# A change to a kernel

A Trainium2 kernel in raw Bass for eight cores. Each change is traced through the code before it is run; then its result is given, and at the end why.

## The inputs

From the reference program:

~~~python
kernel_name = 'mk_decoder_postln_d2_seqx_r8_21abf2'
~~~

The reference program's inputs, by name, type and shape, before any split over the cores:

~~~text
x: float32 [2, 512, 128]
ctx_768: float32 [2, 77, 96]
mask_1x1xSxS2_bk0: bool [1, 1, 512, 77]
L0_attn_ln_g: float32 [128]
L0_attn_ln_b: float32 [128]
L0_attn_Wq: float32 [128, 128]
L0_attn_bq: float32 [128]
L0_attn_Wk: float32 [128, 128]
L0_attn_bk: float32 [128]
L0_attn_Wv: float32 [128, 128]
L0_attn_bv: float32 [128]
L0_attn_Wo: float32 [128, 128]
L0_attn_bo: float32 [128]
L0_xattn_ln_gamma: float32 [128]
L0_xattn_ln_beta: float32 [128]
L0_xattn_Wq: float32 [128, 1024]
L0_xattn_Wkv: float32 [96, 2048]
L0_xattn_Wo: float32 [1024, 128]
L0_xattn_bo: float32 [128]
L0_ffn_shared_w1: float32 [512, 128]
L0_ffn_shared_b1: float32 [512]
L0_ffn_shared_w2: float32 [128, 512]
L0_ffn_shared_b2: float32 [128]
L0_ffn_router_w: float32 [8, 128]
L0_ffn_router_b: float32 [8]
L0_ffn_spec_w1: float32 [8, 512, 128]
L0_ffn_spec_b1: float32 [8, 512]
L0_ffn_spec_w2: float32 [8, 128, 512]
L0_ffn_spec_b2: float32 [8, 128]
L1_attn_ln_w: float32 [128]
L1_attn_ln_b: float32 [128]
L1_attn_Wq: float32 [128, 128]
L1_attn_Wk: float32 [128, 128]
L1_attn_Wv: float32 [128, 256]
L1_attn_Wb: float32 [128, 4]
L1_attn_o_norm_w: float32 [64]
L1_attn_Wo: float32 [256, 128]
L1_xattn_Wq: float32 [128, 128]
L1_xattn_bq: float32 [128]
L1_xattn_Wk: float32 [96, 128]
L1_xattn_bk: float32 [128]
L1_xattn_Wv: float32 [96, 128]
L1_xattn_bv: float32 [128]
L1_xattn_Wo: float32 [128, 128]
L1_xattn_bo: float32 [128]
L1_xattn_ln_gamma: float32 [128]
L1_xattn_ln_beta: float32 [128]
L1_ffn_gate_w: float32 [8, 128]
L1_ffn_expert_gate: float32 [8, 352, 128]
L1_ffn_expert_up: float32 [8, 352, 128]
L1_ffn_expert_down: float32 [8, 128, 352]
L1_ffn_shared_gate: float32 [352, 128]
L1_ffn_shared_up: float32 [352, 128]
L1_ffn_shared_down: float32 [128, 352]
~~~

## The kernel

This version passes the check below. Parts that the changes do not touch are left out, as marked.

~~~python
import numpy as np
import concourse.bass as bass
from concourse import mybir
from contextlib import ExitStack
FP = mybir.dt.float32
U32 = mybir.dt.uint32
I32 = mybir.dt.int32
U8 = mybir.dt.uint8
F16 = mybir.dt.float16
BF16 = mybir.dt.bfloat16
ALU = mybir.AluOpType
ACT = mybir.ActivationFunctionType
AX = mybir.AxisListType
CORES = 8
P = 128
B, S, D = 2, 512, 128
HT = S // P
OT = HT - 1
# ... lines 19 to 25 left out
E = 8
NE = E + 1
F0 = 512
C0 = F0 // P
# ... lines 30 to 32 left out
GH, GK, GV = 4, 32, 64
# ... lines 34 to 48 left out
W = (28, 2, 4, 14, 8, 22, 4, 1, 19, 3, 3, 12, 8, 3, 17, 3, 0, 5, 2, 0, 3, 2, 4, 4, 3)
XS, WS, HS = 2.0 ** 10, 2.0 ** 6, 2.0 ** 4
PASSES = ((0, 0), (0, 1), (1, 0))
# ... lines 52 to 71 left out
def program(nc, a):
    ctx = ExitStack()
    with ctx:
# ... lines 75 to 78 left out
        ps = ctx.enter_context(nc.psum_tensor("ps", [P, 8, 512], FP))
        ident = sb("ident", [P, P])
# ... lines 81 to 94 left out
        cw = cwf[:, :].bitcast(F16).rearrange("p (s e f) -> p s e f", s=2, e=NE)
# ... lines 96 to 109 left out
        xT = sb("xT", [P, S])
        res = sb("res", [P, HT, D])
        pre = sb("pre", [P, HT, D])
        bn6 = sb("bn6", [P, B * HT, 6])
        bn2 = sb("bn2", [P, B * HT, 2])
        rt = sb("rt", [P, 3, 64])
# ... lines 116 to 118 left out
        comb = sb("comb", [P, HT, E])
# ... lines 120 to 161 left out
        hp = cut(2 * 2 * C0 * 512 // 2).bitcast(F16).rearrange("p (a s c n) -> p a s c n", a=2, s=2, n=512)
# ... lines 163 to 179 left out
        xs = cut(S).bitcast(F16).rearrange("p (s n) -> p s n", s=2)
# ... lines 181 to 201 left out
        f_xs = flat[:, 3072:3072 + P].bitcast(F16).rearrange("p (s n) -> p s n", s=2)
        c_stage = [flat[:, 2 * F0 * k:2 * F0 * (k + 1)] for k in range(4)] + [f_stage[:, k, 0:2 * F0] for k in range(FSLOTS)]
        sems = {}
        def s(name):
            if name not in sems:
                sems[name] = sem(name)
            return sems[name]
        LOADS = [("x", res[:, :, :], a["x"].rearrange("(t p) d -> p t d", p=P)),
                 ("x_oth", a_oth, a["x_oth"].rearrange("(t p) d -> p t d", p=P)),
                 ("ident", ident[:, :], a["ident"]),
# ... lines 212 to 236 left out
        def need(eng, *names):
            for n in names:
                if n in LATER_NAMES:
                    eng.wait_ge(s("in_later"), 16 * len(LATER))
                elif n in BEHIND_NAMES:
                    eng.wait_ge(s("in_behind"), 16 * len(BEHIND))
                else:
# ... lines 244 to 250 stand in the diff
        def unit(u):
            o = UH * CTX * (u % 2)
            return b_s[:, u // 2 % 3, o:o + UH * CTX].rearrange("p (h k) -> p h k", k=CTX)
        def vT(p, k):
            o = XW * p + P * (k - p)
            return b_vT[:, o:o + P]
        def per_head(u, at):
            o = at + UH * (u % 6)
# ... lines 259 to 277 left out
        def r_l(which):
            return sm[:, 64:64 + RTILES[which] * E].rearrange("p (t e) -> p t e", e=E)
        def r_e(which):
            return sm[:, 160:160 + RTILES[which] * E].rearrange("p (t e) -> p t e", e=E)
# ... lines 282 to 286 left out
        k_sq, k_inv, k_root = (rt[:, k, 0:NM] for k in range(3))
        q_sq = rt[:, 1, 48:48 + GH]
        K_SQ, K_ROOT = rt[0:CTX, 1, 32:33], rt[0:CTX, 1, 36:37]
        V_ONE, Y_ONE = rt[:, 0, 32:33], rt[:, 0, 36:37]
# ... lines 291 to 296 left out
        def _(sp):
            for name, dst, src in LOADS:
                sp.dma_start(dst, src).then_inc(s("in_" + name), 16)
            for e in range(NE):
                sp.dma_start(c_stage[e], a["cw"][:, e, :]).then_inc(s("in_stage%d" % e), 16)
                if e == EARLY - 1:
                    for name, dst, src in BEHIND:
                        sp.dma_start(dst, src).then_inc(s("in_behind"), 16)
                if e == NE - 1:
                    for name, dst, src in LATER:
                        sp.dma_start(dst, src).then_inc(s("in_later"), 16)
            for e in range(NE):
# ... lines 309 to 314 left out
            sp.dma_start(a["out"], res[:, OT, :]).then_inc(s("stored"), 16)
            sp.wait_ge(s("stored"), 16)
        @block.gpsimd
        def _(pool):
# ... lines 319 to 324 left out
            roots = [0]
            def root(n, v, y, rows=P):
                pool.wait_ge(s("v_ready"), roots[0] + 1)
                roots[0] += 1
                nc.gpsimd.tensor_tensor(y, v, minus_half[0:rows, 0:1].to_broadcast([rows, n]), ALU.pow).then_inc(
                    s("v_root"), 1)
            def weigh(u):
                pool.wait_ge(s("b_rs"), u + 1)
                nc.gpsimd.tensor_tensor(unit(u), unit(u), per_head(u, B_RS).unsqueeze(2).to_broadcast([P, UH, CTX]),
                                        ALU.mult).then_inc(s("b_prob"), 1)
            for at in range(2):
# ... lines 336 to 343 stand in the diff
            nc.gpsimd.memset(d_L, 0.0)
            nc.gpsimd.memset(e_kT[:, EP:EK * P], 0.0).then_inc(s("d_zero"), 1)
            pool.wait_ge(s("d_pair"), 2)
            nc.gpsimd.tensor_tensor(k_root, k_sq, plus_half[:, 0:1].to_broadcast([P, NM]), ALU.pow).then_inc(
# ... lines 348 to 366 left out
            for n, (k0, k1) in enumerate(VG):
# ... lines 368 to 370 left out
            def f_low_part(e):
                pool.wait_ge(s("f_scaled"), e - BY_DVE_F + 1)
                nc.gpsimd.tensor_tensor(fw[:, 1, e, :], f_stage[:, e % FSLOTS, :], fw[:, 0, e, :],
                                        ALU.subtract).then_inc(s("f_split_pool"), 1)
            for e in range(BY_DVE_F, NE - 1):
                f_low_part(e)
            root(GH, rt[:, 0, 0:GH], rt[:, 2, 0:GH])
            root(1, V_ONE, Y_ONE)
            root(1, V_ONE, Y_ONE)
            f_low_part(NE - 1)
            root(1, V_ONE, Y_ONE)
            root(1, V_ONE, Y_ONE)
            for g in range(NE - 1):
                pool.wait_ge(s("f_high"), g + 1)
                nc.gpsimd.tensor_tensor(f_hp[:, g % FS, 1], f_hid[:, g % FS], f_hp[:, g % FS, 0],
                                        ALU.subtract).then_inc(s("f_low"), 1)
            root(1, V_ONE, Y_ONE)
        @block.scalar
        def _(act):
            def turn(use, g=None, b=None, dst=None, w=S):
                act.wait_ge(s("turned"), use + 1)
                kw = {}
                if g:
                    kw["scale"] = col(g)
                if b:
                    kw["bias"] = col(b)
                nc.scalar.activation(xT[:, 0:w] if dst is None else dst, ps[:, TURN_BANK[use], 0:w], ACT.Identity,
                                     **kw).then_inc(s("xT_ready"), 1)
            def high_c(e):
                act.wait_ge(s("in_stage%d" % e), 16)
                nc.scalar.activation(cw[:, 0, e, :], c_stage[e], ACT.Copy, scale=WS).then_inc(
                    s("c_whigh"), 1)
            def high_f(e):
                act.wait_ge(s("in_stage%d" % (len(c_stage) - FSLOTS + e % FSLOTS)), 16 * (e // FSLOTS + 2))
                nc.scalar.activation(fw[:, 0, e, :], f_stage[:, e % FSLOTS, :], ACT.Copy, scale=WS).then_inc(
                    s("f_whigh"), 1)
            def scale_f(e):
                act.wait_ge(s("f_whigh"), e + 1)
                stage = f_stage[:, e % FSLOTS, :]
                nc.scalar.activation(stage, stage, ACT.Copy, scale=WS).then_inc(s("f_scaled"), 1)
# ... lines 411 to 420 left out
            nc.scalar.activation(a_th, ps[:, 4, :], ACT.Tanh, scale=0.5 * 8.0 ** -0.5).then_inc(s("a_th"), 1)
# ... lines 422 to 432 left out
            for g in range(2):
                act.wait_ge(s("b_fold_ps"), B_FOLD["qT"] + g + 1)
                nc.scalar.activation(b_qT[:, 4 * g:4 * g + 4, :], ps[:, g, :].rearrange("p (c n) -> p c n", c=4),
                                     ACT.Copy).then_inc(s("b_fold"), 1)
            high_c(0)
            for g in range(2):
                act.wait_ge(s("b_fold_ps"), B_FOLD["vT"] + g + 1)
                for k in range(2):
                    q = slice(XD * k, XD * k + XD)
                    ins = nc.scalar.activation(
                        b_vT.rearrange("p (c n) -> p c n", n=XZ)[q, 4 * g:4 * g + 4, CTX * k:CTX * k + CTX],
                        ps[q, (4, 7)[g], 0:4 * CTX].rearrange("p (c n) -> p c n", c=4), ACT.Copy)
                ins.then_inc(s("b_fold"), 1)
            def b_keys(g):
# ... lines 447 to 449 left out
                nc.scalar.activation(b_z[:, o:o + n], ps[:, g, 0:n], ACT.Copy, scale=XD ** -0.5).then_inc(s("b_fold"), 1)
            def b_out_values(g):
                n = min(4, XK - 4 * g)
                act.wait_ge(s("b_fold_ps"), B_FOLD["vo"] + g + 1)
                nc.scalar.activation(b_vo[:, 4 * g:4 * g + n, :],
                                     ps[:, (3, 5, 4)[g], 0:P * n].rearrange("p (c n) -> p c n", c=n),
                                     ACT.Copy).then_inc(s("b_fold"), 1)
# ... lines 457 to 465 left out
            turn(X, "x_g", "x_b")
            for e in range(1, 3):
                high_c(e)
            for i in range(NI):
                u = i - LAG
                t = u // 2
                if 0 <= u < UNITS:
                    for k0, k1 in ([(0, 4)] if u % 2 == 0 else [(8, XK)]):
                        act.wait_ge(s("b_turn_ps"), 3 * t + (1 if k0 == 0 else 3))
                        nc.scalar.activation(b_pT[:, k0:k1, :],
                                             ps[:, 4, 0:P * (k1 - k0)].rearrange("p (c n) -> p c n", n=P),
                                             ACT.Copy).then_inc(s("b_pT_act"), 1)
                if 1 <= i <= UNITS:
                    b_exp(i - 1)
                if i == 1:
                    for g in (1, 2):
# ... lines 482 to 496 stand in the diff
                if g >= 2:
                    act.wait_ge(s("c_y"), g - 1)
                for c in range(C0 + 1):
                    if c < C0:
                        if g >= 2:
                            act.wait_ge(s("c_low"), C0 * (g - 2) + c + 1)
                        act.wait_ge(s("c_h_ps"), C0 * g + c + 1)
                        nc.scalar.activation(hid[:, g % 2, c, :], ps[:, c, :], ACT.Gelu_apprx_tanh,
                                             bias=fb1[:, g, c:c + 1], scale=1.0 / (XS * WS)).then_inc(s("c_h"), 1)
                    if c >= 1:
                        act.wait_ge(s("c_h"), C0 * g + c)
                        nc.scalar.activation(hp[:, g % 2, 0, c - 1, :], hid[:, g % 2, c - 1, :], ACT.Copy,
                                             scale=HS).then_inc(s("c_high"), 1)
                if g == 0:
                    act.wait_ge(s("r_gap"), 1)
                    r_gap = sm[:, 300:300 + HT]
                    nc.scalar.activation(r_gap, r_gap, ACT.Tanh, scale=0.5).then_inc(s("r_tanh"), 1)
                if g == 1:
                    act.wait_ge(s("c_combT_ps"), 1)
                    nc.scalar.activation(combT[:, :], ps[0:E, 6, :], ACT.Copy, scale=WS * HS).then_inc(
# ... lines 517 to 525 left out
            turn(G, "d_g", "d_b")
# ... lines 527 to 531 left out
            nc.scalar.activation(beta.rearrange("p (b t h) -> p b t h", b=2, t=2), keys[:, :, :, GH * GK:KB], ACT.Tanh,
                                 scale=0.5).then_inc(s("d_tanh"), 1)
# ... lines 534 to 536 left out
            nc.scalar.activation(d_T[:, 0, 2 * P:S], ps[:, 6, 0:2 * P], ACT.Copy).then_inc(s("d_turn"), 1)
            act.wait_ge(s("d_q_ps"), 1)
            nc.scalar.activation(d_raw[:, HT, :], ps[:, 6, 3 * P:S], ACT.Silu).then_inc(s("d_silu"), 1)
# ... lines 540 to 542 left out
            nc.scalar.activation(d_T[:, 2, P * OT:S], ps[:, 7, 3 * P:S], ACT.Copy).then_inc(s("d_turn"), 1)
            nc.scalar.activation(d_r[:, :, :, GV:96], d_kq[:, 0:HT], ACT.Copy)
# ... lines 545 to 548 left out
            for w in range(2):
                nc.scalar.activation(d_L.rearrange("p (h t) i -> p h t i", h=GH)[:, :, :, CH * w + HB:CH * w + CH],
                                     ps[:, 0:GH, :].rearrange("p h (t j) -> p h t j", t=HT)[:, :, :, HB:CH],
                                     ACT.Copy, scale=low_par[:, w:w + 1]).then_inc(s("d_lower"), 1)
# ... lines 553 to 556 left out
            nc.scalar.activation(d_P, ps[:, 0:GH, P * OT + 2 * CH:P * OT + 3 * CH], ACT.Copy).then_inc(s("d_pt"), 1)
            act.wait_ge(s("e_side_ps"), 1)
            nc.scalar.activation(e_k1[:, :], ps[:, 7, 256:256 + CTX], ACT.Copy).then_inc(s("e_side"), 1)
            for n, (k0, k1) in enumerate(VG):
                act.wait_ge(s("e_side_ps"), n + 2)
                nc.scalar.activation(e_vb[:, k0:k1, :],
                                     ps[:, 4 + n % 2, 0:144 * (k1 - k0)].rearrange("p (k n) -> p k n", n=144),
                                     ACT.Copy).then_inc(s("e_side"), 1)
            act.wait_ge(s("d_root"), 1)
            act.wait_ge(s("d_vsilu"), 1)
            for t in range(HT):
                for h in range(GH):
                    ins = nc.scalar.activation(d_r[:, t, h, 0:GV], d_v[:, t, h, :], ACT.Copy,
                                               scale=k_root[:, GH * t + h:GH * t + h + 1])
                ins.then_inc(s("d_r"), 1)
            def first(t):
                act.wait_ge(s("d_first_ps"), t + 1)
                nc.scalar.activation(d_vb[:, t, :], ps[:, t, 0:GH * 96], ACT.Copy).then_inc(s("d_first_act"), 1)
            def taken(t):
                act.wait_ge(s("d_taken_ps"), t + 1)
                nc.scalar.activation(d_g[:, t, :], ps[:, R2_BANK[t], 0:GH * 96], ACT.Copy).then_inc(s("d_taken_act"), 1)
            def solved(t):
                act.wait_ge(s("d_uw_ps"), t + 1)
                nc.scalar.activation(d_uw[:, t].rearrange("p h w -> p (h w)"), ps[:, t, 0:GH * 96],
                                     ACT.Copy).then_inc(s("d_uw"), 1)
            def transition(n):
                act.wait_ge(s("d_mt"), n)
                nc.scalar.activation(d_m[:, n, :], ps[:, (n + 1) % 2, 384:384 + GK], ACT.Copy, scale=-1.0).then_inc(
# ... lines 585 to 594 left out
            first(3)
# ... lines 596 to 605 left out
            nc.scalar.activation(d_wo, ps[:, OT, 0:GH * 96].rearrange("p (h w) -> p h w", h=GH)[:, :, GV:96],
                                 ACT.Copy).then_inc(s("d_uw"), 1)
# ... lines 608 to 610 left out
            nc.scalar.activation(d_wT, ps[:, OT, 0:P], ACT.Copy).then_inc(s("d_wT"), 1)
# ... lines 612 to 622 left out
            nc.scalar.activation(d_oT, ps[:, 5, 0:2 * P].rearrange("p (w n) -> p w n", w=2), ACT.Copy).then_inc(
# ... lines 624 to 626 left out
            turn(EX, w=P)
            act.wait_ge(s("e_qt_ps"), 1)
            nc.scalar.activation(z[:, 0, :], ps[:, 1, 0:P], ACT.Square, accum_out=rt[:, 0, 48:49]).then_inc(s("e_qsq"), 1)
            act.wait_ge(s("e_q_ps"), 1)
            nc.scalar.activation(e_q, ps[:, 2, 0:P], ACT.Copy).then_inc(s("e_q"), 1)
            for k in range(0, EK, 4):
                w = min(4, EK - k)
                act.wait_ge(s("e_sc"), k // 4 + 1)
                nc.scalar.activation(e_pT[:, k:k + w, :].rearrange("p k n -> p (k n)"), ps[:, 3 + k // 4, 0:P * w],
                                     ACT.Exp).then_inc(s("e_exp"), 1)
# ... lines 637 to 643 stand in the diff
                    act.wait_ge(s("f_y"), g - FS + 1)
                nc.scalar.activation(f_hp[:, g % FS, 0], f_hid[:, g % FS], ACT.Copy).then_inc(s("f_high"), 1)
            for g in range(NE):
                if g >= FS:
                    act.wait_ge(s("f_low"), g - FS + 1)
                act.wait_ge(s("f_gate_ps"), g + 1)
                nc.scalar.activation(f_hid[:, g % FS].rearrange("p c n -> p (c n)"), ps[:, 2 + 2 * (g % 2), 0:C1 * P],
                                     ACT.Silu, scale=1.0 / (XS * WS)).then_inc(s("f_silu"), 1)
                if g == 0:
                    act.wait_ge(s("r_shift"), 1)
                    nc.scalar.activation(r_e(1), r_e(1), ACT.Tanh, scale=0.5).then_inc(s("r_tanh"), 1)
                if g >= 1:
                    f_high(g - 1)
            f_high(NE - 1)
        @block.vector
        def _(dve):
            done = [0]
            def link(ins, between=None):
                done[0] += 1
                ins.then_inc(s("dve_chain"), 1)
                at = done[0]
                if between:
                    between()
                dve.wait_ge(s("dve_chain"), at)
            def inv_sqrt(v, y, w, between=None):
                link(nc.vector.tensor_scalar(y.bitcast(I32), v.bitcast(I32), -0.5, MAGIC, ALU.mult, ALU.add))
                link(nc.vector.tensor_tensor(w, y, y, ALU.mult))
                link(nc.vector.scalar_tensor_tensor(w, w, 0.375 ** 0.5, v, ALU.mult, ALU.mult))
                link(nc.vector.scalar_tensor_tensor(w, w, -1.25 / 0.375 ** 0.5, w, ALU.add, ALU.mult))
                link(nc.vector.scalar_tensor_tensor(y, w, 1.875, y, ALU.add, ALU.mult))
                if between:
                    between()
                link(nc.vector.tensor_tensor(w, y, y, ALU.mult))
# ... lines 677 to 689 stand in the diff
                nc.vector.tensor_scalar(part, v, guard, 0.375 ** 0.5, op, ALU.mult)
                link(nc.vector.tensor_scalar(V, v, guard, None, op))
                link(nc.vector.tensor_scalar(y.bitcast(I32), V.bitcast(I32), -0.5, MAGIC, ALU.mult, ALU.add))
                link(nc.vector.tensor_scalar(w, y, y, part, ALU.mult, ALU.mult))
                link(nc.vector.scalar_tensor_tensor(w, w, -1.25 / 0.375 ** 0.5, w, ALU.add, ALU.mult))
# ... lines 695 to 698 left out
            def stats(src, t0, t1, at=0):
                for t in range(t0, t1):
                    ins = nc.vector.bn_stats(bn6[:, at + t, :], src[:, t, :])
                return ins
            def means(t0, t1):
                for t in range(t0, t1):
                    ins = nc.vector.bn_aggr(bn2[:, t, :], bn6[:, t, :])
                link(ins)
            def apply(src, dst, y, t0=0, t1=HT, at=0, tell=False):
                for t in range(t0, t1):
                    ins = nc.vector.tensor_scalar(dst[:, t, :], src[:, t, :], bn2[:, at + t, 0:1], y[:, t - t0:t - t0 + 1],
                                                  ALU.subtract, ALU.mult)
                    if tell:
# ... lines 712 to 732 stand in the diff
                inv_sqrt(v, y, w)
                apply(src, dst2, y[:, HT:2 * HT], tell=True)
                link(apply(src, dst, y))
            def rowb(n, k):
                return row(n).unsqueeze(1).to_broadcast([P, k, ROFF[n][1]])
            def shift(bank):
                L, Ex, m = r_l(1), r_e(1), sm[:, 300:301]
                dve.wait_ge(s("r_logit"), 2)
                link(nc.vector.tensor_copy(L, ps[:, bank, 0:E].rearrange("p (t e) -> p t e", e=E)))
                link(nc.vector.tensor_reduce(m, L, AX.X, ALU.max))
                nc.vector.tensor_tensor(Ex, L, m.unsqueeze(2).to_broadcast([P, 1, E]),
                                        ALU.subtract).then_inc(s("r_shift"), 1)
# ... lines 745 to 751 left out
            def which_ones(n, L, between=None):
                top, at = r_top(n), sm[:, 352:352 + n * E].rearrange("p (t e) -> p t e", e=E)
                for t in range(n):
                    ins = nc.vector.max_index(idx[:, t, :], top[:, t, :], L[:, t, :])
                link(ins, between)
                link(nc.vector.tensor_copy(at, idx[:, 0:n, :]))
                return at
            def place(which, at):
                n = RTILES[which]
# ... lines 761 to 763 left out
                for k in range(2):
                    ins = nc.vector.tensor_tensor(hit[k], iota, at[:, :, k:k + 1].to_broadcast([P, n, E]), ALU.is_equal)
# ... lines 766 to 769 left out
                nc.vector.tensor_tensor(comb[:, 0:n, :], hit[0], hit[1], ALU.add).then_inc(s("r_comb"), 1)
                dve.wait_ge(s("r_comb"), which + 1)
            r_gap = sm[:, 300:300 + HT]
            def gap(bank):
                L, top = r_l(0), r_top(HT)
                dve.wait_ge(s("r_logit"), 1)
                link(nc.vector.tensor_tensor(L, ps[:, bank, 0:HT * E].rearrange("p (t e) -> p t e", e=E),
                                             rowb("f_rb", HT), ALU.add))
                likeliest(HT, L)
                nc.vector.tensor_tensor(r_gap, top[:, :, 0], top[:, :, 1], ALU.subtract).then_inc(s("r_gap"), 1)
            def route_by_gap():
                at = which_ones(HT, r_l(0))
# ... lines 782 to 786 left out
            def route(eps, beside):
# ... lines 788 to 792 left out
                at = which_ones(1, L, beside[0])
# ... lines 794 to 813 left out
            nc.vector.tensor_scalar(v[:, 0:HT], bn2[:, 0:HT, 1], EPS, None, ALU.add).then_inc(s("v_ready"), 1)
# ... lines 815 to 817 left out
            nc.vector.tensor_scalar(v[:, HT:], bn2[:, HT:, 1], EPS, None, ALU.add).then_inc(s("v_ready"), 1)
            roots[0] = 2
            dve.wait_ge(s("v_root"), 1)
            apply(res, z, y, tell=True)
            dve.wait_ge(s("v_root"), 2)
            link(apply(a_oth, a_zo, y[:, HT:], at=HT))
            dve.wait_ge(s("z_ready"), HT)
            nc.vector.tensor_tensor(a_zo, z[:, :, :], a_zo, ALU.subtract).then_inc(s("z_ready"), HT)
# ... lines 826 to 829 left out
            nc.vector.scalar_tensor_tensor(pre[:, :, :], res[:, :, :], 2.0, rowb("a_bo", HT), ALU.mult, ALU.add)
# ... lines 831 to 837 left out
            nc.vector.tensor_copy(ident_b[:, :], ident[:, :])
            nc.vector.tensor_scalar(mask_b[:, :, :], mask_b[:, :, :], 1.0, 1e30, ALU.subtract, ALU.mult).then_inc(
                s("b_mask"), 1)
            dve.wait_ge(s("a_y"), 1)
            nc.vector.tensor_tensor(pre[:, :, :], ps[:, 5, :].rearrange("p (t d) -> p t d", t=HT),
                                    pre[:, :, :], ALU.add).then_inc(s("a_yadd"), 1)
            dve.wait_ge(s("a_yadd"), 1)
            norm_twice(pre, res, z)
            link(nc.vector.tensor_tensor(pre[:, :, :], res[:, :, :], rowb("x_bo", HT), ALU.add))
            def split_c(e):
                c_high_done(dve, e)
                nc.vector.scalar_tensor_tensor(cw[:, 1, e, :], c_stage[e], WS, cw[:, 0, e, :], ALU.mult,
                                               ALU.subtract).then_inc(s("c_split"), 1)
            def b_add(t):
                dve.wait_ge(s("b_y"), t + 1)
                nc.vector.tensor_tensor(pre[:, t, :], ps[:, Y_BANK[t], 0:128], pre[:, t, :], ALU.add).then_inc(
# ... lines 854 to 856 left out
            for i in range(NI):
# ... lines 858 to 863 left out
                if i < UNITS:
                    dve.wait_ge(s("b_sc"), i + 1)
                    nc.vector.tensor_reduce(per_head(i, B_MAX).rearrange("p (b j) -> p b j", b=2), score_ps(i), AX.X,
# ... lines 867 to 869 left out
                if 1 <= i <= UNITS:
                    dve.wait_ge(s("b_exp"), i)
                    link(nc.vector.tensor_reduce(per_head(i - 1, B_SUM), unit(i - 1), AX.X, ALU.add))
                    nc.vector.reciprocal(per_head(i - 1, B_RS), per_head(i - 1, B_SUM)).then_inc(s("b_rs"), 1)
                if u >= 2 and u % 2 == 0:
# ... lines 875 to 898 stand in the diff
                for c in range(C0):
                    dve.wait_ge(s("c_high"), C0 * g + c + 1)
                    nc.vector.scalar_tensor_tensor(hp[:, g % 2, 1, c, :], hid[:, g % 2, c, :], HS,
                                                   hp[:, g % 2, 0, c, :], ALU.mult,
                                                   ALU.subtract).then_inc(s("c_low"), 1)
            def split_f(e):
                dve.wait_ge(s("f_whigh"), e + 1)
                nc.vector.scalar_tensor_tensor(fw[:, 1, e, :], f_stage[:, e % FSLOTS, :], WS, fw[:, 0, e, :], ALU.mult,
                                               ALU.subtract).then_inc(s("f_split"), 1)
            def e_keys():
# ... lines 909 to 915 left out
                roots[0] += 1
            def e_keys_scaled():
                dve.wait_ge(s("v_root"), roots[0])
                nc.vector.tensor_scalar(e_kv[:, 0:128], e_kv[:, 0:128], K_ROOT, None, ALU.mult).then_inc(s("e_kn"), 1)
            c_low(0)
            route_by_gap()
            for g in range(NE):
# ... lines 923 to 928 stand in the diff
                    dve.wait_ge(s("c_b2"), 1)
                    link(nc.vector.tensor_tensor(pre[:, :, :], ps[:, 6, :].rearrange("p (t d) -> p t d", t=HT),
                                                 pre[:, :, :], ALU.add))
                if g in F_BESIDE_C:
                    split_f(F_BESIDE_C.index(g))
                if g in C_BESIDE_C:
                    split_c(IN_B + C_BESIDE_C.index(g))
                if g == 4:
# ... lines 937 to 943 stand in the diff
            nc.vector.tensor_scalar(half_of[:, 1:2], low, 1.0, None, ALU.add)
            link(nc.vector.tensor_reduce(parity[:, :], ident[:, :].rearrange("p (c q k) -> p q c k", q=2, k=CH),
                                         AX.XY, ALU.add))
            link(nc.vector.tensor_tensor(low_par[:, :], parity[:, :], low.to_broadcast([P, 2]), ALU.mult))
# ... lines 948 to 957 left out
            link(nc.vector.tensor_reduce(k_sq, d_sq[:, 0:HT, :].rearrange("p t (h k) -> p (t h) k", k=GK), AX.X, ALU.add))
# ... lines 959 to 981 left out
            def at(room, off, *dims):
                buf, base = rooms[room]
                row_len = int(np.prod(buf.shape[1:]))
                whole = buf[tuple(slice(None) for _ in buf.shape)]
# ... lines 986 to 1018 left out
            nc.vector.transpose(inv_a, at("x", 0, (CH, HB), (0, 2), (1, HB))).then_inc(s("d_inv"), 1)
# ... lines 1020 to 1053 left out
            nc.vector.tensor_tensor(d_uw[:, OT, :, 0:GV], d_uw[:, OT, :, 0:GV], ps[:, 0:GH, 0:GV], ALU.subtract).then_inc(s("d_u"), 1)
            vv, yy = rt[:, 0, 0:GH], rt[:, 2, 0:GH]
# ... lines 1056 to 1062 left out
            link(nc.vector.tensor_reduce(vv, d_osq.rearrange("p (h w) -> p h w", h=GH), AX.X, ALU.add))
            root(yy, nc.vector.scalar_tensor_tensor(vv, vv, 1.0 / GV, q_sq, ALU.mult, ALU.add))
            dve.wait_ge(s("d_y"), 1)
            for h in range(GH):
                link(nc.vector.scalar_tensor_tensor(pre[:, OT, :], ps[:, Y_HEAD[h % 2], P * (h // 2):P * (h // 2) + P],
                                                    yy[:, h:h + 1], pre[:, OT, :], ALU.mult, ALU.add))
            norm_own()
            qp, vv = ps[:, 1, 0:P], rt[:, 0, 48:49]
            dve.wait_ge(s("e_qsq"), 1)
            yy = root_one(vv, 1e-24, ALU.max)
            nc.vector.tensor_scalar(e_qs, qp, yy, (D // EH) ** -0.5, ALU.mult, ALU.mult).then_inc(s("e_qs"), 1)
            nc.vector.tensor_tensor(pre[:, OT, :], qp, row("e_bo"), ALU.add).then_inc(s("e_base"), 1)
            link(nc.vector.tensor_tensor(res[:, OT, :], res[:, OT, :], row("e_b"), ALU.add))
            dve.wait_ge(s("e_pv"), 1)
            den = rt[:, 0, 16:32]
            link(nc.vector.reciprocal(den, ps[:, 6, 128:144]))
            nc.vector.tensor_tensor(e_o.rearrange("p (h d) -> p h d", h=EH),
                                    ps[:, 6, 0:128].rearrange("p (h d) -> p h d", h=EH),
                                    den.unsqueeze(2).to_broadcast([P, EH, D // EH]), ALU.mult).then_inc(s("e_o"), 1)
            dve.wait_ge(s("e_y"), 1)
            y = ps[:, 2, 256:384]
            link(nc.vector.bn_stats(bn6[:, OT, :], y))
            means(OT, HT)
            nc.vector.scalar_tensor_tensor(z[:, OT, :], y, bn2[:, OT, 0:1], row("e_g"), ALU.subtract, ALU.mult)
            y = root_one(bn2[:, OT, 1:2], EPS, ALU.add)
            link(nc.vector.scalar_tensor_tensor(pre[:, OT, :], z[:, OT, :], y, res[:, OT, :], ALU.mult, ALU.add))
# ... lines 1089 to 1095 stand in the diff
                gather(g, 6 + g % 2, (OT,), 1.0 / (WS * HS)).then_inc(s("f_acc"), 1)
                dve.wait_ge(s("f_acc"), g + 1)
            def f_h(g):
                dve.wait_ge(s("f_silu"), g + 1)
                dve.wait_ge(s("f_up_ps"), g + 1)
                h = f_hid[:, g % FS].rearrange("p c n -> p (c n)")
                nc.vector.scalar_tensor_tensor(h, ps[:, 3 + 2 * (g % 2), 0:C1 * P], HS / (XS * WS), h, ALU.mult,
# ... lines 1103 to 1105 left out
            for g in range(4, NE):
                f_h(g)
                f_acc(g - 3)
            f_acc(NE - 3)
            dve.wait_ge(s("f_high"), NE)
            last = (NE - 1) % FS
            nc.vector.tensor_tensor(f_hp[:, last, 1], f_hid[:, last], f_hp[:, last, 0],
                                    ALU.subtract).then_inc(s("f_last"), 1)
            for g in (NE - 2, NE - 1):
                f_acc(g)
            norm_own(tell=False).then_inc(s("out_ready"), 1)
        @block.tensor
        def _(pe):
            mm = nc.tensor.matmul
            def turn(use, src, tiles=range(HT)):
                for n, t in enumerate(tiles):
                    pe.wait_ge(s("z_ready"), TILES_BEFORE[use] + n + 1)
                    ins = nc.tensor.transpose(ps[:, TURN_BANK[use], 128 * n:128 * n + 128], src[:, t, :], ident[:, :])
                ins.then_inc(s("turned"), 1)
            def keep_warm(n, bank, w=512, at=0, start=True):
                for _ in range(n):
                    mm(ps[:, bank, at:at + w], warm[:, 0:128], warm[:, 0:w], start=start, stop=True,
                       skip_group_check=not start)
            pe.wait_ge(s("warm"), 1)
            keep_warm(W[0], 7)
            need(pe, "ident")
            turn(A, z)
            keep_warm(W[23], 5)
            need(pe, "wa")
            pe.wait_ge(s("xT_ready"), A + 1)
            mm(ps[:, 0, :], wa[:, 0, :], xT[:, :], start=True, stop=True).then_inc(s("a_q_ps"), 1)
            turn(AD, a_zo)
            keep_warm(W[24], 5)
            pe.wait_ge(s("xT_ready"), AD + 1)
# ... lines 1140 to 1144 left out
            mm(ps[:, 3, :], wa[:, 2, :], xT[:, :], start=True, stop=True).then_inc(s("a_v_ps"), 1)
# ... lines 1146 to 1194 left out
            pe.wait_ge(s("xT_ready"), X + 1)
            def b_scores(u):
# ... lines 1197 to 1204 left out
                for b in range(2):
                    bank = 2 * (u % 2) + b
                    o = UC * CTX * (2 * half + b)
                    mm(ps[:, bank, 0:UC * CTX], ident_b[:, :],
                       mask_b[:, t, :].unsqueeze(1).to_broadcast([P, UC, CTX]), start=True, stop=False,
                       skip_group_check=True)
# ... lines 1211 to 1219 left out
            def b_turn_unit(u):
# ... lines 1221 to 1224 left out
                if u % 2 == 0:
                    if t >= 1:
                        pe.wait_ge(s("b_pT_act"), 2 * t)
                    b_turn_p(t, 0, 4, 4)
                else:
# ... lines 1230 to 1232 left out
                    pe.wait_ge(s("b_pT_act"), 2 * t + 1)
                    b_turn_p(t, 8, XK, 4)
            def b_project(t):
                if t >= 2:
                    pe.wait_ge(s("b_yadd"), t - 1)
                for k in range(XK):
                    if k == 0:
                        pe.wait_ge(s("b_pT_act"), 2 * t + 1)
                    if k == 4:
                        pe.wait_ge(s("b_pT_dve"), t + 1)
                    if k == 8:
                        pe.wait_ge(s("b_pT_act"), 2 * t + 2)
# ... lines 1245 to 1249 left out
            for i in range(1, NI):
# ... lines 1251 to 1260 left out
                elif i < LAG:
                    keep_warm(W[22], 6)
            def logits(which, bank):
                pe.wait_ge(s("xT_ready"), (F, H)[which] + 1)
                for t in range(RTILES[which]):
# ... lines 1266 to 1273 stand in the diff
                if g == 0:
                    pe.wait_ge(s("x_high"), 1)
                c_done(pe, g)
                for c in range(C0):
                    if g == 0 and c == 2:
                        logits(0, 6)
                    if g >= 1:
                        pe.wait_ge(s("c_h"), C0 * (g - 1) + c + 1)
                    for i, (p, q) in enumerate(X_PASSES):
                        if g == 0 and c == 0 and q == 1:
                            pe.wait_ge(s("x_low"), 1)
                        ins = mm(ps[:, c, :], cw[:, p, g, 128 * c:128 * c + 128], xs[:, q, :],
                                 start=(i == 0), stop=(i == 2))
                    ins.then_inc(s("c_h_ps"), 1)
# ... lines 1288 to 1303 stand in the diff
                if g >= 1:
                    c_out(g - 1)
                if g == 1:
                    pe.wait_ge(s("r_comb"), 1)
                    for t in range(HT):
                        ins = nc.tensor.transpose(ps[0:E, 6, 128 * t:128 * t + 128], comb[:, t, :], ident[:, :])
# ... lines 1310 to 1320 left out
            keep_warm(W[5], 6)
            turn(G, z)
            keep_warm(W[6], 3)
            pe.wait_ge(s("xT_ready"), G + 1)
            for t in range(HT):
                ins = mm(ps[:, 4 + t // 2, KB * (t % 2):KB * (t % 2) + KB], xT[:, 128 * t:128 * t + 128], wd[:, 0:KB],
# ... lines 1327 to 1329 left out
            mm(ps[:, 6, 3 * P:S], xT[:, P * OT:S], wd[:, KB:KB + P], start=True, stop=True).then_inc(s("d_q_ps"), 1)
            pe.wait_ge(s("e_kn"), 1)
            for b in range(2):
                pe.wait_ge(s("d_silu"), b + 1)
                for t in (2 * b, 2 * b + 1):
                    ins = nc.tensor.transpose(ps[:, 7 - b, 128 * (t % 2):128 * (t % 2) + 128], d_raw[:, t, :], ident[:, :])
                ins.then_inc(s("d_turn_ps"), 1)
            keep_warm(W[7], 3)
            pe.wait_ge(s("d_turn"), 2)
            for h in range(GH):
                q = slice(GK * h, GK * h + GK)
# ... lines 1341 to 1347 left out
            nc.tensor.transpose(ps[:, 7, 3 * P:S], d_raw[:, HT, :], ident[:, :]).then_inc(s("d_turn_ps"), 1)
# ... lines 1349 to 1363 left out
            nc.tensor.transpose(ps[:, 7, 256:256 + CTX], e_kv[:, 0:128], ident[0:CTX, 0:CTX]).then_inc(
# ... lines 1365 to 1376 left out
            def in_pairs(out, left, right, heads, start, stop):
                for h in heads:
                    for c in range(CT // 2):
                        q = slice(2 * CH * c, 2 * CH * c + 2 * CH)
                        ins = mm(out[q, 96 * h:96 * h + 96], left(h)[q, :], right[q, 96 * h:96 * h + 96],
                                 start=start(h), stop=stop, tile_position=(2 * CH * c, 2 * CH * c),
                                 skip_group_check=True)
                return ins
            EACH, LOW, HIGH = range(GH), range(GH // 2), range(GH // 2, GH)
            def first(t, heads=EACH):
# ... lines 1387 to 1409 left out
            def d_new(n):
                t, c = divmod(n, CT)
                q, o = slice(CH * c, CH * c + CH), GV * (n // len(SB))
                for h in range(GH):
                    ins = mm(ps[GK * h:GK * h + GK, SB[n % len(SB)], o:o + GV], d_kq[q, t, h, :], d_uw[q, t, h, 0:GV],
                             start=(n < len(SB)), stop=(n == 0), tile_position=(CH * c, GK * h),
                             skip_group_check=True)
# ... lines 1417 to 1424 left out
            def d_against_state(n):
                c = n - CT * OT
                for w, side in enumerate((d_wT[:, CH * c:CH * c + CH], d_T[:, 2, CH * n:CH * n + CH])):
                    for h in range(GH):
                        k = slice(GK * h, GK * h + GK)
                        ins = mm(ps[CH * c:CH * c + CH, h, GV * w:GV * w + GV], side[k, :], d_S[k, n, :],
                                 start=(w == 0), stop=(w == 0), tile_position=(GK * h, CH * c),
                                 skip_group_check=True)
# ... lines 1433 to 1462 left out
            def rest_of_slot(n):
# ... lines 1464 to 1481 left out
                elif n == 11:
                    pe.wait_ge(s("d_uw"), OT + 1)
                    nc.tensor.transpose(ps[:, OT, 0:P], d_wo.rearrange("p h k -> p (h k)"), ident[:, :]).then_inc(
# ... lines 1485 to 1536 left out
            pe.wait_ge(s("xT_ready"), EX + 1)
            mm(ps[:, 1, 0:P], xT[:, 0:P], we[:, 0, :], start=False, stop=True).then_inc(s("e_qt_ps"), 1)
            keep_warm(W[12], 6)
            pe.wait_ge(s("e_qs"), 1)
            nc.tensor.transpose(ps[:, 2, 0:P], e_qs, ident[:, :]).then_inc(s("e_q_ps"), 1)
# ... lines 1542 to 1558 left out
            nc.tensor.transpose(ps[:, 7, 0:P], e_o, ident[:, :]).then_inc(s("e_oT_ps"), 1)
# ... lines 1560 to 1564 left out
            def f_hidden(g):
                if g == 0:
                    pe.wait_ge(s("x_high"), 2)
# ... lines 1568 to 1570 left out
                for up, free, full in ((0, "f_silu", "f_gate_ps"), (1, "f_h", "f_up_ps")):
                    if g >= 2:
                        pe.wait_ge(s(free), g - 1)
                    for i, (p, q) in enumerate(X_PASSES):
                        if g == 0 and q == 1:
                            pe.wait_ge(s("x_low"), 2)
# ... lines 1577 to 1581 left out
            def f_out(g):
# ... lines 1583 to 1585 left out
                for i, (p, q) in enumerate(PASSES):
                    if p == 1:
                        pe.wait_ge(s("f_low" if g < NE - 1 else "f_last"), g + 1 if g < NE - 1 else 1)
# ... lines 1589 to 1615 left out
def kernel(**inputs):
# ... lines 1617 to 1655 left out
    for core in range(CORES):
        b, own = divmod(core, HT)
        after = P * (own + 1)
        def turned(v):
# ... lines 1660 to 1672 left out
~~~

## The check

Each version is built for the chip and then run in the instruction-level simulator with its race detector on. The run must end, and the outputs must be finite and agree with the reference within bounds. A version can fail by a data race, a semaphore race, a deadlock, NaN or inf, wrong values, a read of memory that it has not written, or a refusal by the build. The simulator fills memory that was never written with NaN and refuses most reads of bytes that still belong to an earlier tile. The race detector takes semaphore waits and drains, with what follows from them, as order. Queue order serves between TensorE's matmuls and transposes, except in the row-tile case below; on another engine it does not order a compute instruction's write after an earlier compute instruction's read, whatever the distance. It also counts as data races, when nothing orders them, two engines on one PSUM bank and 32-partition quadrant, reads included; two matmuls from different row tiles of one tiling mode into one bank and quadrant; and two Pool instructions in which different Q7 cores both read or both write the same 16 partitions, the cores being counted from each operand's start partition. A wait on an engine's compute instruction covers its earlier compute instructions. Most reads of SBUF or PSUM bytes last written under another tensor's name are refused, padding included.

## Change 1, to the kernel above

~~~diff
--- before.py
+++ after.py
@@ -244,7 +244,8 @@
                     eng.wait_ge(s("in_" + n), 16)
         A, AD, X, F, G, EX, H = range(7)
         TILES_BEFORE = {A: 0, AD: HT, X: 2 * HT, F: 3 * HT, G: 4 * HT, EX: 5 * HT, H: 5 * HT + 1}
-        TURN_BANK = {A: 6, AD: 7, X: 6, F: 7, G: 6, EX: 0, H: 0}
+        TURN_BANK = {A: 6, AD: 7, X: 6, F: 4, G: 6, EX: 0, H: 0}
+        OWN_BANK = 5
         NI = UNITS + LAG
         def over(p):
             return [k for k in range(XK) if P * k < 2 * CTX * (p + 1) and P * (k + 1) > 2 * CTX * p]
@@ -336,8 +337,10 @@
                 root(HT, rt[:, 0, HT * at:HT * at + HT], rt[:, 2, HT * at:HT * at + HT])
             for u in range(UNITS):
                 weigh(u)
+            root(OT, rt[:, 0, 0:OT], rt[:, 2, 0:OT])
+            root(1, V_ONE, Y_ONE)
             root(1, K_SQ, K_ROOT, CTX)
-            pool.wait_ge(s("c_acc"), NE)
+            pool.wait_ge(s("c_acc"), NE - 1 + HT)
             nc.gpsimd.memset(inv_x[:, :], 0.0).then_inc(s("d_zero"), 1)
             pool.wait_ge(s("d_zero"), 1)
             nc.gpsimd.memset(inv_x[:, 0:HB * CH:CH + 1], 1.0).then_inc(s("d_zero"), 1)
@@ -482,15 +485,16 @@
                         b_out_values(g)
                 if 1 <= i < NE - 2:
                     high_c(i + 2)
-            def split_x(which, w, dst):
-                use = (F, H)[which]
-                act.wait_ge(s("turned"), use + 1)
-                nc.scalar.activation(dst[:, 0, :], ps[:, TURN_BANK[use], 0:w], ACT.Copy, scale=XS).then_inc(
-                    s("x_high"), 1)
-                act.wait_ge(s("x_low"), which + 1)
-                turn(use, w=w)
             table(ACT.Gelu_apprx_tanh)
-            split_x(0, S, xs)
+            act.wait_ge(s("c_turned"), 1)
+            nc.scalar.activation(xs[:, 0, 0:P * OT], ps[:, TURN_BANK[F], 0:P * OT], ACT.Copy, scale=XS).then_inc(
+                s("c_x_high"), 1)
+            act.wait_ge(s("turned"), F + 1)
+            nc.scalar.activation(xs[:, 0, P * OT:S], ps[:, OWN_BANK, 0:P], ACT.Copy, scale=XS).then_inc(
+                s("x_high"), 1)
+            act.wait_ge(s("x_low"), 1)
+            nc.scalar.activation(xT[:, 0:P * OT], ps[:, TURN_BANK[F], 0:P * OT], ACT.Copy)
+            nc.scalar.activation(xT[:, P * OT:S], ps[:, OWN_BANK, 0:P], ACT.Copy).then_inc(s("xT_ready"), 1)
             need(act, "fb1")
             c_done(act, IN_B - 1)
             for g in range(NE):
@@ -637,7 +641,10 @@
             table(ACT.Silu)
             act.wait_ge(s("e_oT_ps"), 1)
             nc.scalar.activation(e_oT, ps[:, 7, 0:P], ACT.Copy).then_inc(s("e_oT"), 1)
-            split_x(1, P, f_xs)
+            act.wait_ge(s("turned"), H + 1)
+            nc.scalar.activation(f_xs[:, 0, :], ps[:, TURN_BANK[H], 0:P], ACT.Copy, scale=XS).then_inc(s("x_high"), 1)
+            act.wait_ge(s("x_low"), 2)
+            turn(H, w=P)
             def f_high(g):
                 act.wait_ge(s("f_h"), g + 1)
                 if g >= FS:
@@ -677,13 +684,16 @@
                 link(nc.vector.scalar_tensor_tensor(w, w, -0.5, v, ALU.mult, ALU.mult))
                 link(nc.vector.scalar_tensor_tensor(y, w, 1.5, y, ALU.add, ALU.mult))
             roots = [0]
-            def root(y, ins):
+            def root(y, ins, between=None):
                 ins.then_inc(s("v_ready"), 1)
                 roots[0] += 1
-                dve.wait_ge(s("v_root"), roots[0])
+                at = roots[0]
+                if between:
+                    between()
+                dve.wait_ge(s("v_root"), at)
                 return y
-            def root_one(v, guard, op):
-                return root(Y_ONE, nc.vector.tensor_scalar(V_ONE, v, guard, None, op))
+            def root_one(v, guard, op, between=None):
+                return root(Y_ONE, nc.vector.tensor_scalar(V_ONE, v, guard, None, op), between)
             def inv_sqrt_one(v, guard, op, n=P):
                 V, half, part, w, y = (rt[0:n, 0, 32 + k:33 + k] for k in range(5))
                 nc.vector.tensor_scalar(half, v, guard, -0.5, op, ALU.mult)
@@ -712,21 +722,15 @@
                         ins.then_inc(s("z_ready"), 1)
                 return ins
             EPS = 1e-5
-            def norm(src, dst, t0=0, t1=HT, known=0, tell=False):
-                link(stats(src, t0 + known, t1))
-                means(t0, t1)
-                v, w, y = (rt[:, k, 0:t1 - t0] for k in range(3))
-                link(nc.vector.tensor_scalar(v, bn2[:, t0:t1, 1], EPS, None, ALU.add))
-                inv_sqrt(v, y, w)
-                return apply(src, dst, y, t0, t1, tell=tell)
             def norm_own(tell=True):
                 link(stats(pre, OT, HT))
                 means(OT, HT)
                 y = root_one(bn2[:, OT, 1:2], EPS, ALU.add)
                 return apply(pre, res, y, OT, HT, tell=tell)
-            def norm_twice(src, dst, dst2):
-                link(stats(src, 0, HT))
-                means(0, HT)
+            def norm_twice(src, dst, dst2, known=False):
+                if not known:
+                    link(stats(src, 0, HT))
+                    means(0, HT)
                 v, w, y = (rt[:, k, 0:2 * HT] for k in range(3))
                 nc.vector.tensor_scalar(v[:, 0:HT], bn2[:, 0:HT, 1], EPS, None, ALU.add)
                 link(nc.vector.tensor_scalar(v[:, HT:2 * HT], bn2[:, 0:HT, 1], 1.0 + EPS, EPS * EPS, ALU.mult, ALU.add))
@@ -875,24 +879,31 @@
                     b_add(t - 1)
                 if u >= 2 and u % 2 == 1:
                     dve.wait_ge(s("b_yadd"), t)
-                    stats(pre, t - 1, t)
+                    ins = stats(pre, t - 1, t)
+            link(ins)
+            means(0, OT)
+            apply(pre, res, root(rt[:, 2, 0:OT], nc.vector.tensor_scalar(rt[:, 0, 0:OT], bn2[:, 0:OT, 1], EPS, None,
+                                                                         ALU.add)), 0, OT, tell=True)
             b_add(OT)
             dve.wait_ge(s("b_yadd"), HT)
-            norm(pre, res, known=OT, tell=True)
+            link(stats(pre, OT, HT))
+            means(OT, HT)
+            def low_x(high, done, bank, q, dst):
+                dve.wait_ge(s(high), done)
+                return nc.vector.scalar_tensor_tensor(dst[:, 1, q], ps[:, bank, 0:q.stop - q.start], XS, dst[:, 0, q],
+                                                      ALU.mult, ALU.subtract)
+            y = root_one(bn2[:, OT, 1:2], EPS, ALU.add, lambda: low_x("c_x_high", 1, TURN_BANK[F], slice(0, P * OT), xs))
+            apply(pre, res, y, OT, HT, tell=True)
+            low_x("x_high", 1, OWN_BANK, slice(P * OT, S), xs).then_inc(s("x_low"), 1)
             dve.wait_ge(s("z_ready"), TILES_BEFORE[F] + HT)
             need(dve, "rows")
             link(nc.vector.tensor_tensor(pre[:, :, :], res[:, :, :], rowb("f_b2", HT), ALU.add))
-            def low_x(which, w, dst):
-                dve.wait_ge(s("x_high"), which + 1)
-                nc.vector.scalar_tensor_tensor(dst[:, 1, :], ps[:, TURN_BANK[(F, H)[which]], 0:w], XS, dst[:, 0, :],
-                                               ALU.mult, ALU.subtract).then_inc(s("x_low"), 1)
             def gather(g, bank, tiles, w0):
                 for n, t in enumerate(tiles):
                     y = ps[:, bank, 128 * n:128 * n + 128]
                     by = w0 if g == 0 else comb[:, n, g - 1:g]
                     ins = nc.vector.scalar_tensor_tensor(pre[:, t, :], y, by, pre[:, t, :], ALU.mult, ALU.add)
                 return ins
-            low_x(0, S, xs)
             need(dve, "tabs")
             gap(6)
             def c_low(g):
@@ -923,6 +934,8 @@
                 if g + 1 < NE:
                     c_low(g + 1)
                 dve.wait_ge(s("c_y"), g + 1)
+                if g == NE - 1:
+                    break
                 gather(g, 4 + g % 2, range(HT), 1.0 / (WS * HS)).then_inc(s("c_acc"), 1)
                 dve.wait_ge(s("c_acc"), g + 1)
                 if g == 2:
@@ -937,7 +950,25 @@
                     e_keys()
                 if g == 6:
                     e_keys_scaled()
-            norm_twice(pre, res, z)
+            def last_of_c(t):
+                dve.wait_ge(s("c_y"), NE + t)
+                nc.vector.scalar_tensor_tensor(pre[:, t, :], ps[:, t, 0:P],
+                                               comb[:, t, NE - 2:NE - 1], pre[:, t, :], ALU.mult,
+                                               ALU.add).then_inc(s("c_acc"), 1)
+            def stats_of_c(t):
+                dve.wait_ge(s("c_acc"), NE + t)
+                return stats(pre, t, t + 1)
+            last_of_c(0)
+            last_of_c(1)
+            stats_of_c(0)
+            last_of_c(2)
+            stats_of_c(1)
+            last_of_c(3)
+            link(stats_of_c(2))
+            means(0, OT)
+            link(stats_of_c(OT))
+            means(OT, HT)
+            norm_twice(pre, res, z, known=True)
             nc.vector.tensor_tensor(pre[:, OT, :], res[:, OT, :], res[:, OT, :], ALU.add)
             low = tab("low16")[:, CH - 1:CH]
             nc.vector.tensor_scalar(half_of[:, 0:1], low, -1.0, None, ALU.mult)
@@ -1089,7 +1120,7 @@
             norm_own()
             dve.wait_ge(s("z_ready"), TILES_BEFORE[H] + 1)
             link(nc.vector.tensor_copy(pre[:, OT, :], res[:, OT, :]))
-            low_x(1, P, f_xs)
+            low_x("x_high", 2, TURN_BANK[H], slice(0, P), f_xs).then_inc(s("x_low"), 1)
             shift(1)
             def f_acc(g):
                 dve.wait_ge(s("f_y"), g + 1)
@@ -1266,8 +1297,15 @@
                     ins = mm(ps[:, bank, E * t:E * t + E], xT[:, 128 * t:128 * t + 128], router[:, which, :],
                              start=True, stop=True)
                 ins.then_inc(s("r_logit"), 1)
-            keep_warm(W[3], 5)
-            turn(F, res)
+            def turn_f(t, bank, n):
+                pe.wait_ge(s("z_ready"), TILES_BEFORE[F] + t + 1)
+                return nc.tensor.transpose(ps[:, bank, P * n:P * n + P], res[:, t, :], ident[:, :])
+            pe.wait_ge(s("b_pT_act"), 2 * HT)
+            for t in range(OT):
+                ins = turn_f(t, TURN_BANK[F], t)
+            ins.then_inc(s("c_turned"), 1)
+            keep_warm(W[3], 6)
+            turn_f(OT, OWN_BANK, 0).then_inc(s("turned"), 1)
             need(pe, "router", "fb2")
             keep_warm(W[4], 6)
             def c_hidden(g):
@@ -1288,16 +1326,25 @@
             def c_out(g):
                 if g >= 2:
                     pe.wait_ge(s("c_acc"), g - 1)
-                for c in range(C0):
-                    pe.wait_ge(s("c_low"), C0 * g + c + 1)
+                def part(c, t, out, first):
+                    for i, (p, q) in enumerate(PASSES):
+                        ins = mm(out,
+                                 hp[:, g % 2, p, c, 128 * t:128 * t + 128],
+                                 cw[:, q, g, F0 + D * c:F0 + D * c + D],
+                                 start=(first and i == 0), stop=(c == C0 - 1 and i == 2), skip_group_check=True)
+                    return ins
+                if g < NE - 1:
+                    for c in range(C0):
+                        pe.wait_ge(s("c_low"), C0 * g + c + 1)
+                        for t in range(HT):
+                            ins = part(c, t, ps[:, 4 + g % 2, 128 * t:128 * t + 128], t == 0 and c == 0)
+                    ins.then_inc(s("c_y"), 1)
+                else:
+                    pe.wait_ge(s("c_low"), C0 * g + C0)
                     for t in range(HT):
-                        for i, (p, q) in enumerate(PASSES):
-                            ins = mm(ps[:, 4 + g % 2, 128 * t:128 * t + 128],
-                                     hp[:, g % 2, p, c, 128 * t:128 * t + 128],
-                                     cw[:, q, g, F0 + D * c:F0 + D * c + D],
-                                     start=(t == 0 and c == 0 and i == 0), stop=(c == C0 - 1 and i == 2),
-                                     skip_group_check=True)
-                ins.then_inc(s("c_y"), 1)
+                        for c in range(C0):
+                            ins = part(c, t, ps[:, t, 0:P], c == 0)
+                        ins.then_inc(s("c_y"), 1)
             for g in range(NE + 1):
                 if g < NE:
                     c_hidden(g)
~~~

### Trace

1. The diff, hunk by hunk:
 - Constants: F turns into bank 4, with a new `OWN_BANK = 5`.
 - Pool: `root(OT…)` and `root(1, V_ONE, Y_ONE)` come before the K root. The `c_acc` wait goes from NE=9 to NE-1+HT=12.
 - ACT: `split_x` is replaced by inline copies with semaphores `c_turned`, `c_x_high`, `x_high`, `x_low`. The H copy is written out inline.
 - DVE helpers: `root`/`root_one` take `between`. `norm` is gone, and `norm_twice` has `known`.
 - DVE end of B: tiles 0..2 are normalised first, tile 3 after; `low_x` is rewritten.
 - DVE C loop: `break` at g=8, then `last_of_c`/`stats_of_c`. The H `low_x` call changes.
 - PE: `turn_f`, the warm matmuls move to bank 6, and `c_out` for g=8 goes into banks 0..3.

2. Pool root pairing. Pool order is 2 roots, 8 weighs, then root 3 (`rt[:, 2, 0:OT]`), root 4 (Y_ONE), root 5 (K). DVE sets `roots[0] = 2`; `root(rt[:, 2, 0:OT]…)` makes 3, `root_one` makes 4, and the e_keys `roots[0] += 1` makes 5. The three write and wait in that same order. Both use start partition 0, so each Q7 core keeps its own 16 partitions. The counts match.

3. DVE end of B. The last loop trip has u=7, t=3: it waits `b_yadd` 3 and runs stats on tile 2 into `ins`. `link(ins)` waits on that instruction, which covers the earlier bn_stats of tiles 0 and 1. `means(0, OT)` links. The tensor_scalar writes rt[:,0,0:3], increments v_ready, and Pool answers. `apply` indexes y[:, t-0] for t=0..2, inside the three columns, and z_ready goes to 13, 14, 15. Then `b_add(OT)`, the wait for b_yadd 4, and stats and means of tile 3, all linked.

4. Is there a cycle through the new `between`? DVE signals v_ready 4, then waits `c_x_high` 1 before v_root. ACT gives that after `c_turned` 1. PE gives c_turned after z_ready 15 and `b_pT_act` 8, which ACT makes in its loop (two per t, four t) before reaching this code. `b_add(OT)` needs b_y 4, which PE issued before turn_f. No link goes back to tile 3, so there is no cycle.

5. Bank 4. The last B readers are the ACT b_pT copies, closed by `pe.wait_ge(s("b_pT_act"), 2 * HT)`. PE writes three transposes (384 columns), ACT reads after c_turned, and DVE reads after c_x_high. ACT's second read, for xT, waits `x_low` 1, put on the later DVE instruction and so covering the bank-4 one. c_out(0) writes bank 4 only after c_h, which follows the xT copies on ACT. Each pair is ordered.

6. Bank 5. The own transpose waits z_ready 16, after all B work on DVE. ACT reads after `turned` 4; A, AD and X made 3. DVE reads after x_high 1, and ACT rereads after x_low 1. PE's next write there is c_out(1), much later.

7. Does `keep_warm(W[3], 6)` meet the pending `b_add(OT)`? It runs after z_ready 15 but perhaps before tile 3 is added. The read is at `Y_BANK[OT]`, and Y_BANK is left out. `b_project` waits `b_yadd` t-1 from t=2, the shape of two alternating banks, so bank 6 holding tile 2 and another bank tile 3 would be clean; b_add(2) precedes z_ready 13. The printed lines show no conflict but cannot exclude one.

8. xs and xT. ACT writes xs[:,0,0:384] earlier than before. c_turned sits on a PE transpose after every B matmul, and matmuls start and complete in program order. DVE's remaining B work touches pre, bn6, bn2, rt and PSUM only, all outside the cut space. xs low columns are written 0:384 and 384:512, all of them. PE waits x_high 1 and x_low 1, each on the last write of its engine and so covering the earlier part. xT_ready goes up once, as F needs.

9. C tail, PE. c_out(0..7) is the old code with `first = t==0 and c==0`. For g=8 it waits c_low 36. DVE's c_low needs c_high 36, and that ACT work follows every gelu read of banks 0..3, so the write is ordered after them. Each bank t gets start=True at c=0,i=0, clearing its own bank, then 11 accumulating matmuls. c_y becomes 9, 10, 11, 12.

10. C tail, DVE. At g=8 it waits c_y 9 and breaks, with c_acc at 8. last_of_c(t) waits c_y 9+t, reads bank t, uses comb column 7 (old g-1=7), and takes c_acc to 9+t. stats_of_c(t) waits c_acc 9+t: equal. Reads of bank t run beside PE writes of bank t+1, different banks. Pool's wait for 12 comes after c_y 12. Bank 3 is next written by `keep_warm(W[6], 3)`, behind turn(G) and its z_ready, after last_of_c(3).

11. What does the break skip? Only entries at g=8. c_b2, the g==4 block and g==6 come earlier. C weights split at g=8 would be too late for c_y 9 even in the old code. F_BESIDE_C is left out, so an entry 8 cannot be ruled out. Other hidden waits on c_acc or c_y are likewise not visible.

12. Statistics: `link(stats_of_c(2))` covers bn6 tiles 0..2, means(0,3) follows, then tile 3. norm_twice(known=True) then reads a complete bn2. The rt y columns were last read by the F applies, which the z_ready 16 wait closes.

13. H path: ACT waits turned 7 and makes x_high 2. DVE `low_x("x_high", 2, …slice(0, P), f_xs)` makes x_low 2, and `turn(H, w=P)` follows. This is the old sequence. The new stt has one PSUM input, which is legal.

14. Weighing: the printed lines close every new handoff. The riskiest new access is the read of bank 4 by two engines beside PE's work, closed by `act.wait_ge(s("x_low"), 1)` and the c_turned/c_x_high pair. What remains is the hidden Y_BANK against the warm matmuls in bank 6. A pass is forecast.

Verdict before the run: it passes the check (chance of passing: 80 in 100).

### Result

The version passed the check. It also gave the right result on a Trainium2 chip.

## Why change 1 passed

A near version failed with a data race:

~~~text
RaceCondition: Single-core race (core 0)
READ(bn6) without proper synchronization with prior op WRITE(bn6) which is DVE instruction #103, but this READ is only synchronized with DVE instructions through #101.
Prior Instruction I-938 : DVE BNStats wait:S[b_yadd]>=3 out=[dt.float32@bn6_set+12:[[48, 128], [1, 6]]] in=[dt.float32@pre_set+256:[[512, 128], [1, 128]]] 
Current Instruction I-941 : DVE BNStatsAggregate out=[dt.float32@bn2_set+4:[[16, 128], [1, 2]]] in=[dt.float32@bn6_set+12:[[48, 128], [1, 6]]]  update:S[dve_chain]++1
~~~

From that version to this one (the hunks that bear on the fault; 9 others are left out):

~~~diff
--- before.py
+++ after.py
@@ -878,5 +880,6 @@
                 if u >= 2 and u % 2 == 1:
                     dve.wait_ge(s("b_yadd"), t)
-                    stats(pre, t - 1, t)
+                    ins = stats(pre, t - 1, t)
+            link(ins)
             means(0, OT)
             apply(pre, res, root(rt[:, 2, 0:OT], nc.vector.tensor_scalar(rt[:, 0, 0:OT], bn2[:, 0:OT, 1], EPS, None,
~~~

The new code runs `means(0, OT)` before the last tile is added. Inside the B loop each statistics call is left unlinked, and the last trip writes `bn6` for tile 2. `link(ins)` makes DVE wait on that `bn_stats`. A wait on an engine's compute instruction covers its earlier compute instructions, so tiles 0 and 1 are covered too.

The near version had plain `stats(pre, t - 1, t)` and no link. Its message names exactly that pair. The writer is a BNStats waiting `b_yadd` >= 3, reading `pre` at offset 256 (tile 2) and writing `bn6` at 12 (2 × 6). The reader is the BNStatsAggregate that writes `bn2` at 4 (2 × 2) and increments `dve_chain`, the last of `means(0, OT)`. DVE was synchronised only through #101; the writer is #103.

The rule comes from the checker, which takes waits and drains as order. The Trainium skill's Vector engine page agrees for the chip: the pipeline flush does not make a same-engine read-after-write safe.

In the kernel before the change, `norm(pre, res, known=OT, tell=True)` linked the last tile's statistics before any aggregate, and that wait covered tile 2.

The trace in hindsight. The forecast was right. Step 3 decided it: it closed the `bn6` read by `link(ins)`, the very line whose absence the near version's run shows. Recounted and correct: z_ready 13 to 16, b_pT_act 8, c_low 36, 11 accumulating matmuls per bank, c_y and c_acc up to 12. One step is false in a detail: step 8 says that DVE's remaining B work touches `pre`, `bn6`, `bn2`, `rt` and PSUM only, but `apply(pre, res, y, OT, HT, tell=True)` also writes `res`. `res` is a tensor of its own outside the cut space, so the step's conclusion stands. Step 14 ranked bank 4 as the riskiest access and did not name the `bn6` link. Step 7 rested on the left-out `Y_BANK`, and step 11 on the left-out `F_BESIDE_C` and hidden waits. The pass settles those doubts for the checker; the separate chip run gave the right result.

To carry over. When a change moves a DVE aggregate ahead of a later linked instruction, find which wait had covered the earlier unlinked writes and check that a wait or an explicit drain that covers the last of them still stands before the read.
